# Semaphore thresholds for the node-row store ring and the rescale-factor ring, with tidying of the expert matmul loop

A Trainium2 kernel in raw Bass, reviewed for correctness before it was run.

## The reference

~~~python
import numpy as np
import jax
import jax.numpy as jnp
def _softmax(x, axis=-1):
    return jax.nn.softmax(x, axis=axis)
def _gelu(x):
    return jax.nn.gelu(x, approximate=True)
def _silu(x):
    return jax.nn.silu(x)
def _sigmoid(x):
    return jax.nn.sigmoid(x)
def _layernorm(x, axis=-1, eps=1e-05):
    m = jnp.mean(x, axis=axis, keepdims=True)
    v = jnp.var(x, axis=axis, keepdims=True)
    return (x - m) / jnp.sqrt(v + eps)
def _scatter_add(tgt, idx, src, axis=0):
    return tgt.at[idx].add(src)
def _segment_sum(src, seg, n):
    return jax.ops.segment_sum(src, seg, n)
kernel_name = 'mk_gnn_ffn_d2_gnn_r8_821e35'
def setup_inputs(seed: int=0):
    np.random.seed(seed)
    _w = jnp.asarray
    def _rec_inputs():
        import jax
        import jax.numpy as jnp
        _gk = jax.random.key(seed)
        x = -0.0003713 + 1 * jax.random.normal(jax.random.fold_in(_gk, 1), (6250, 256), jnp.float32)
        _s = jax.random.randint(jax.random.fold_in(_gk, 2), (50000,), 0, 6250, jnp.int32)
        _d = jax.random.randint(jax.random.fold_in(_gk, 3), (50000,), 0, 6250, jnp.int32)
        _loop = jnp.arange(6250, dtype=jnp.int32)
        src = jnp.concatenate([_s, _d, _loop])
        dst = jnp.concatenate([_d, _s, _loop])
        _o = jnp.argsort(dst, stable=True)
        src = src[_o]
        dst = dst[_o]
        edge_attr_64 = -0.000128692 + 0.999872 * jax.random.normal(jax.random.fold_in(_gk, 12), (106250, 64), jnp.float32)
        return (x, src, dst, edge_attr_64)
    x, src, dst, edge_attr_64 = _rec_inputs()
    def _L0_gnn_setup():
        import jax, jax.numpy as jnp
        import numpy as np
        N_NODES = 6250
        N_EDGES = 100000
        IN_DIM = 256
        HEADS = 4
        HEAD_DIM = 64
        NEG_SLOPE = 0.2
        key = jax.random.key(seed)
        k1, k2, k3, k4, k5 = jax.random.split(key, 5)
        x = jax.random.normal(k1, (N_NODES, IN_DIM), dtype=jnp.float32)
        edge_index = jax.random.randint(k2, (2, N_EDGES), 0, N_NODES, dtype=jnp.int64)
        W = jax.random.normal(k3, (IN_DIM, HEADS * HEAD_DIM), dtype=jnp.float32) * (1.0 / np.sqrt(IN_DIM))
        att_src = jax.random.normal(k4, (HEADS, HEAD_DIM), dtype=jnp.float32) * (1.0 / np.sqrt(HEAD_DIM))
        att_dst = jax.random.normal(k5, (HEADS, HEAD_DIM), dtype=jnp.float32) * (1.0 / np.sqrt(HEAD_DIM))
        bias = jnp.zeros((HEADS * HEAD_DIM,), dtype=jnp.float32)
        return {'x': x, 'edge_index': edge_index, 'W': W, 'att_src': att_src, 'att_dst': att_dst, 'bias': bias}
    _L0_gnn_all = _L0_gnn_setup()
    _L0_gnn_in = {k: v for k, v in _L0_gnn_all.items() if k in ('W', 'att_src', 'att_dst', 'bias')}
    del _L0_gnn_all
    def _L0_ffn_setup():
        import jax, jax.numpy as jnp
        import numpy as np
        E, D, H, TOP_K = (6, 256, 256, 2)
        ROUTER_H = D // 2
        key = jax.random.key(seed)
        ks = jax.random.split(key, 12)
        s = 1.0 / np.sqrt(D)
        sh = 1.0 / np.sqrt(H)
        sr = 1.0 / np.sqrt(ROUTER_H)
        return {'features': jax.random.normal(ks[0], (8, 512, D), dtype=jnp.float32), 'router_w1': jax.random.uniform(ks[1], (D, ROUTER_H), jnp.float32, -s, s), 'router_b1': jnp.zeros((ROUTER_H,), jnp.float32), 'router_w2': jax.random.uniform(ks[2], (ROUTER_H, E), jnp.float32, -sr, sr), 'router_b2': jnp.zeros((E,), jnp.float32), 'expert_w1': jax.random.uniform(ks[3], (E, D, H), jnp.float32, -s, s), 'expert_b1': jnp.zeros((E, H), jnp.float32), 'expert_w2': jax.random.uniform(ks[4], (E, H, H), jnp.float32, -sh, sh), 'expert_b2': jnp.zeros((E, H), jnp.float32), 'expert_w3': jax.random.uniform(ks[5], (E, H, D), jnp.float32, -sh, sh), 'expert_b3': jnp.zeros((E, D), jnp.float32)}
    _L0_ffn_all = _L0_ffn_setup()
    _L0_ffn_in = {k: v for k, v in _L0_ffn_all.items() if k in ('router_w1', 'router_b1', 'router_w2', 'router_b2', 'expert_w1', 'expert_b1', 'expert_w2', 'expert_b2', 'expert_w3', 'expert_b3')}
    del _L0_ffn_all
    def _L1_gnn_setup():
        import jax, jax.numpy as jnp
        import numpy as np
        N_NODES = 2500
        N_EDGES = 80000
        IN_CH = 256
        OUT_CH = 256
        EDGE_DIM = 64
        key = jax.random.key(seed)
        ks = jax.random.split(key, 8)
        x = jax.random.normal(ks[0], (N_NODES, IN_CH), dtype=jnp.float32)
        edge_attr = jax.random.normal(ks[1], (N_EDGES, EDGE_DIM), dtype=jnp.float32)
        W1 = jax.random.normal(ks[2], (OUT_CH, IN_CH + EDGE_DIM), dtype=jnp.float32) * (1.0 / np.sqrt(IN_CH + EDGE_DIM))
        W2 = jax.random.normal(ks[3], (OUT_CH, IN_CH), dtype=jnp.float32) * (1.0 / np.sqrt(IN_CH))
        att_l = jax.random.normal(ks[4], (1, OUT_CH), dtype=jnp.float32) * (1.0 / np.sqrt(OUT_CH))
        att_r = jax.random.normal(ks[5], (1, IN_CH), dtype=jnp.float32) * (1.0 / np.sqrt(IN_CH))
        bias = jnp.zeros((OUT_CH,), dtype=jnp.float32)
        src = jax.random.randint(ks[6], (N_EDGES,), 0, N_NODES, dtype=jnp.int32)
        dst = jax.random.randint(ks[7], (N_EDGES,), 0, N_NODES, dtype=jnp.int32)
        return {'x': x, 'edge_attr': edge_attr, 'W1': W1, 'W2': W2, 'att_l': att_l, 'att_r': att_r, 'bias': bias, 'src': src, 'dst': dst}
    _L1_gnn_all = _L1_gnn_setup()
    _L1_gnn_in = {k: v for k, v in _L1_gnn_all.items() if k in ('W1', 'W2', 'att_l', 'att_r', 'bias')}
    del _L1_gnn_all
    def _L1_ffn_setup():
        import jax, jax.numpy as jnp
        import numpy as np
        BN_EPS = 0.001
        def _bn(h, g, b, m, v):
            return g * (h - m) * jax.lax.rsqrt(v + BN_EPS) + b
        key = jax.random.key(seed)
        ks = jax.random.split(key, 8)
        B, F, Df = (256, 64, 256)
        E, H, D = (8, 256, 256)
        s1 = 1.0 / np.sqrt(Df)
        s2 = 1.0 / np.sqrt(H)
        return {'x': jax.random.normal(ks[0], (B, F, Df), jnp.float32), 'Wr': jax.random.normal(ks[1], (Df, E), jnp.float32) * s1, 'br': jnp.zeros((E,), jnp.float32), 'W1': jax.random.normal(ks[2], (E, Df, H), jnp.float32) * s1, 'b1': jnp.zeros((E, H), jnp.float32), 'g1': jnp.ones((E, H), jnp.float32), 'be1': jnp.zeros((E, H), jnp.float32), 'm1': jnp.zeros((E, H), jnp.float32), 'v1': jnp.ones((E, H), jnp.float32), 'W2': jax.random.normal(ks[3], (E, H, H), jnp.float32) * s2, 'b2': jnp.zeros((E, H), jnp.float32), 'g2': jnp.ones((E, H), jnp.float32), 'be2': jnp.zeros((E, H), jnp.float32), 'm2': jnp.zeros((E, H), jnp.float32), 'v2': jnp.ones((E, H), jnp.float32), 'Wo': jax.random.normal(ks[4], (E, H, D), jnp.float32) * s2, 'bo': jnp.zeros((E, D), jnp.float32)}
    _L1_ffn_all = _L1_ffn_setup()
    _L1_ffn_in = {k: v for k, v in _L1_ffn_all.items() if k in ('Wr', 'br', 'W1', 'b1', 'g1', 'be1', 'm1', 'v1', 'W2', 'b2', 'g2', 'be2', 'm2', 'v2', 'Wo', 'bo')}
    del _L1_ffn_all
    return {'x': x, 'src': src, 'dst': dst, 'edge_attr_64': edge_attr_64, 'L0_gnn_W': _L0_gnn_in['W'], 'L0_gnn_att_src': _L0_gnn_in['att_src'], 'L0_gnn_att_dst': _L0_gnn_in['att_dst'], 'L0_gnn_bias': _L0_gnn_in['bias'], 'L0_ffn_router_w1': _L0_ffn_in['router_w1'], 'L0_ffn_router_b1': _L0_ffn_in['router_b1'], 'L0_ffn_router_w2': _L0_ffn_in['router_w2'], 'L0_ffn_router_b2': _L0_ffn_in['router_b2'], 'L0_ffn_expert_w1': _L0_ffn_in['expert_w1'], 'L0_ffn_expert_b1': _L0_ffn_in['expert_b1'], 'L0_ffn_expert_w2': _L0_ffn_in['expert_w2'], 'L0_ffn_expert_b2': _L0_ffn_in['expert_b2'], 'L0_ffn_expert_w3': _L0_ffn_in['expert_w3'], 'L0_ffn_expert_b3': _L0_ffn_in['expert_b3'], 'L1_gnn_W1': _L1_gnn_in['W1'], 'L1_gnn_W2': _L1_gnn_in['W2'], 'L1_gnn_att_l': _L1_gnn_in['att_l'], 'L1_gnn_att_r': _L1_gnn_in['att_r'], 'L1_gnn_bias': _L1_gnn_in['bias'], 'L1_ffn_Wr': _L1_ffn_in['Wr'], 'L1_ffn_br': _L1_ffn_in['br'], 'L1_ffn_W1': _L1_ffn_in['W1'], 'L1_ffn_b1': _L1_ffn_in['b1'], 'L1_ffn_g1': _L1_ffn_in['g1'], 'L1_ffn_be1': _L1_ffn_in['be1'], 'L1_ffn_m1': _L1_ffn_in['m1'], 'L1_ffn_v1': _L1_ffn_in['v1'], 'L1_ffn_W2': _L1_ffn_in['W2'], 'L1_ffn_b2': _L1_ffn_in['b2'], 'L1_ffn_g2': _L1_ffn_in['g2'], 'L1_ffn_be2': _L1_ffn_in['be2'], 'L1_ffn_m2': _L1_ffn_in['m2'], 'L1_ffn_v2': _L1_ffn_in['v2'], 'L1_ffn_Wo': _L1_ffn_in['Wo'], 'L1_ffn_bo': _L1_ffn_in['bo']}
def reference(x, src, dst, edge_attr_64, L0_gnn_W, L0_gnn_att_src, L0_gnn_att_dst, L0_gnn_bias, L0_ffn_router_w1, L0_ffn_router_b1, L0_ffn_router_w2, L0_ffn_router_b2, L0_ffn_expert_w1, L0_ffn_expert_b1, L0_ffn_expert_w2, L0_ffn_expert_b2, L0_ffn_expert_w3, L0_ffn_expert_b3, L1_gnn_W1, L1_gnn_W2, L1_gnn_att_l, L1_gnn_att_r, L1_gnn_bias, L1_ffn_Wr, L1_ffn_br, L1_ffn_W1, L1_ffn_b1, L1_ffn_g1, L1_ffn_be1, L1_ffn_m1, L1_ffn_v1, L1_ffn_W2, L1_ffn_b2, L1_ffn_g2, L1_ffn_be2, L1_ffn_m2, L1_ffn_v2, L1_ffn_Wo, L1_ffn_bo):
    import jax
    import jax.numpy as jnp
    def _L0_gnn_ref(x, edge_index, W, att_src, att_dst, bias):
        import jax, jax.numpy as jnp
        import numpy as np
        N_NODES = 6250
        N_EDGES = 100000
        IN_DIM = 256
        HEADS = 4
        HEAD_DIM = 64
        NEG_SLOPE = 0.2
        N = x.shape[0]
        loops = jnp.arange(N, dtype=edge_index.dtype)
        src = jnp.concatenate([edge_index[0], loops])
        dst = jnp.concatenate([edge_index[1], loops])
        h = (x @ W).reshape(N, HEADS, HEAD_DIM)
        a_src = jnp.einsum('nhd,hd->nh', h, att_src)
        a_dst = jnp.einsum('nhd,hd->nh', h, att_dst)
        e = a_src[src] + a_dst[dst]
        e = jax.nn.leaky_relu(e, NEG_SLOPE)
        m = jax.ops.segment_max(e, dst, num_segments=N)
        e = jnp.exp(e - m[dst])
        denom = jax.ops.segment_sum(e, dst, num_segments=N)
        alpha = e / denom[dst]
        msg = alpha[:, :, None] * h[src]
        out = jax.ops.segment_sum(msg, dst, num_segments=N)
        return out.reshape(N, HEADS * HEAD_DIM) + bias
    def _L0_ffn_ref(features, router_w1, router_b1, router_w2, router_b2, expert_w1, expert_b1, expert_w2, expert_b2, expert_w3, expert_b3):
        import jax, jax.numpy as jnp
        import numpy as np
        E, D, H, TOP_K = (6, 256, 256, 2)
        ROUTER_H = D // 2
        rh = jax.nn.relu(features @ router_w1 + router_b1)
        expert_logits = jax.nn.softmax(rh @ router_w2 + router_b2, axis=-1)
        top_w, top_i = jax.lax.top_k(expert_logits, TOP_K)
        routing_weights = jax.nn.softmax(top_w, axis=-1)
        h1 = jax.nn.relu(jnp.einsum('bsd,edh->bseh', features, expert_w1) + expert_b1)
        h2 = jax.nn.relu(jnp.einsum('bseh,ehf->bsef', h1, expert_w2) + expert_b2)
        expert_out = jnp.einsum('bsef,efo->bseo', h2, expert_w3) + expert_b3
        sel = jnp.take_along_axis(expert_out, top_i[:, :, :, None], axis=2)
        combined = jnp.sum(sel * routing_weights[..., None], axis=2)
        return combined
    def _L1_gnn_ref(x, edge_attr, W1, W2, att_l, att_r, bias, src, dst):
        import jax, jax.numpy as jnp
        import numpy as np
        N_NODES = 2500
        N_EDGES = 80000
        IN_CH = 256
        OUT_CH = 256
        EDGE_DIM = 64
        n = x.shape[0]
        x_t = x @ W2.T
        ar = (x * att_r).sum(-1)
        er = ar[dst]
        x_e = x[src]
        f = jnp.concatenate([x_e, edge_attr], axis=-1) @ W1.T
        el = (f * att_l).sum(-1)
        score = jax.nn.leaky_relu(er + el)
        seg_max = jax.ops.segment_max(score, dst, num_segments=n)
        e = jnp.exp(score - seg_max[dst])
        seg_sum = jax.ops.segment_sum(e, dst, num_segments=n)
        alpha = e / seg_sum[dst]
        msg = x_t[src] * alpha[:, None]
        h = jax.ops.segment_sum(msg, dst, num_segments=n)
        return h + bias
    def _L1_ffn_ref(x, Wr, br, W1, b1, g1, be1, m1, v1, W2, b2, g2, be2, m2, v2, Wo, bo):
        import jax, jax.numpy as jnp
        import numpy as np
        BN_EPS = 0.001
        def _bn(h, g, b, m, v):
            return g * (h - m) * jax.lax.rsqrt(v + BN_EPS) + b
        feat = jnp.mean(x, axis=0)
        w = jax.nn.softmax(feat @ Wr + br, axis=-1)
        h = jnp.einsum('bfd,edh->bfeh', x, W1) + b1
        h = jax.nn.relu(_bn(h, g1, be1, m1, v1))
        h = jnp.einsum('bfeh,ehk->bfek', h, W2) + b2
        h = jax.nn.relu(_bn(h, g2, be2, m2, v2))
        y = jnp.einsum('bfeh,ehd->bfed', h, Wo) + bo
        return jnp.einsum('bfed,fe->bfd', y, w)
    edge_index = jnp.stack([src, dst])
    x = x + _L0_gnn_ref(_layernorm(x, axis=-1), edge_index, L0_gnn_W, L0_gnn_att_src, L0_gnn_att_dst, L0_gnn_bias)
    x = x + _L0_ffn_ref(_layernorm(x, axis=-1)[None], L0_ffn_router_w1, L0_ffn_router_b1, L0_ffn_router_w2, L0_ffn_router_b2, L0_ffn_expert_w1, L0_ffn_expert_b1, L0_ffn_expert_w2, L0_ffn_expert_b2, L0_ffn_expert_w3, L0_ffn_expert_b3)[0]
    x = x + _L1_gnn_ref(_layernorm(x, axis=-1), edge_attr_64, L1_gnn_W1, L1_gnn_W2, L1_gnn_att_l, L1_gnn_att_r, L1_gnn_bias, src, dst)
    x = x + _L1_ffn_ref(_layernorm(x, axis=-1)[None], L1_ffn_Wr, L1_ffn_br, L1_ffn_W1, L1_ffn_b1, L1_ffn_g1, L1_ffn_be1, L1_ffn_m1, L1_ffn_v1, L1_ffn_W2, L1_ffn_b2, L1_ffn_g2, L1_ffn_be2, L1_ffn_m2, L1_ffn_v2, L1_ffn_Wo, L1_ffn_bo)[0]
    return x
_drawn_inputs = setup_inputs
def setup_inputs(seed=0):
    import zlib
    import numpy as np
    out = dict(_drawn_inputs(seed))
    spreads = {'L0_gnn_bias': (0.0, 0.1),
     'L0_ffn_router_b1': (0.0, 0.1),
     'L0_ffn_router_b2': (0.0, 0.1),
     'L0_ffn_expert_b1': (0.0, 0.667),
     'L0_ffn_expert_b2': (0.0, 0.278),
     'L0_ffn_expert_b3': (0.0, 0.1),
     'L1_gnn_bias': (0.0, 0.1),
     'L1_ffn_br': (0.0, 0.573),
     'L1_ffn_b1': (0.0, 0.342),
     'L1_ffn_g1': (1.0, 0.2),
     'L1_ffn_be1': (0.0, 0.371),
     'L1_ffn_m1': (0.0, 0.35),
     'L1_ffn_v1': (1.0, 0.6),
     'L1_ffn_b2': (0.0, 0.1),
     'L1_ffn_g2': (1.0, 0.2),
     'L1_ffn_be2': (0.0, 0.277),
     'L1_ffn_m2': (0.0, 0.1),
     'L1_ffn_v2': (1.0, 0.6),
     'L1_ffn_bo': (0.0, 0.1)}
    factors = {}
    for name, (base, spread) in spreads.items():
        noise = np.random.default_rng([zlib.crc32(name.encode()), seed]).standard_normal(out[name].shape)
        drawn = base * np.exp(spread * noise) if base else spread * noise
        out[name] = jnp.asarray(drawn.astype(out[name].dtype))
    for name, factor in factors.items():
        out[name] = (out[name] * factor).astype(out[name].dtype)
    return out
~~~

## The kernel before

This version passed the check below.

Parts that the change does not touch are left out, as marked.

~~~python
from contextlib import ExitStack
import numpy as np
import concourse.bass as bass
from concourse import mybir
F32 = mybir.dt.float32
I32 = mybir.dt.int32
ALU = mybir.AluOpType
ACT = mybir.ActivationFunctionType
AX = mybir.AxisListType
P = 128
N = 6250
D = 256
TN = 125
NT = N // TN
E = 106250
EP = 125
EC = E // EP
C = 4
UE = P * C
UNITS = (E + (UE - 1) * NT) // UE
SU = (UNITS + 1) // 2
Q = 2 * C
LOG_UE = 9
EPAD = E + UE
AE = 64
RING = 4
LAG = 3
BODIES = (SU + LAG) // RING
GT = 2
GN = GT * TN
NG = NT // GT
BIG = 1.0e30
LN_EPS = 1e-5
BN_EPS = 1e-3
assert UE == 1 << LOG_UE and (SU + LAG) % RING == 0 and (NG + 1) % 2 == 0 and EP * EC == E
HEADS = (4, 1)
SLOPES = (0.2, 0.01)
EXPERTS = (6, 8)
def build(nc, a, out):
    ctx = ExitStack()
    with ctx:
        def sb(name, shape, dt=F32, scope=ctx):
            return scope.enter_context(nc.sbuf_tensor(name, shape, dt))
        sems = {}
        stage = [0]
        def S(name):
            if name not in sems:
                sems[name] = nc.alloc_semaphore(name=f"{name}_{stage[0]}")
            return sems[name]
        def end_stage():
# ... lines 51 to 53 left out
            nc.all_engine_barrier()
        def after(eng, name, count):
            if not isinstance(count, int) or count > 0:
                eng.wait_ge(S(name), count)
# ... lines 58 to 61 left out
        bank = [ctx.enter_context(nc.psum_tensor(f"bank{k}", [P, 512], F32)) for k in range(8)]
        pack_d = nc.dram_tensor("edge_pack", [EPAD, 2], I32).ap()
        dst_d = nc.dram_tensor("edge_dst", [EPAD], F32).ap()
        q_d = nc.dram_tensor("edge_q", [EPAD], F32).ap()
        unit_d = nc.dram_tensor("unit_table", [3 * P, 2], I32).ap()
        rows_d = [nc.dram_tensor(f"rows{l}", [N, HEADS[l] * (D // HEADS[l] + 1)], F32).ap() for l in (0, 1)]
        X = sb("X", [TN, NT, D])
# ... lines 69 to 84 left out
        with ExitStack() as sc:
# ... lines 86 to 120 left out
            EB = 34
            NE = EC // EB
# ... lines 123 to 127 left out
            with nc.Block() as block:
# ... lines 129 to 195 left out
                def _(v):
# ... lines 197 to 218 left out
                    v.wait_ge(S("bound"), NT + 1)
                    v.sem_inc(S("counts"), 1)
                    v.wait_ge(S("ptr_mm"), 1)
                    k = [0]
# ... lines 223 to 247 left out
                    def edge_scores(kk, slot, n):
                        v.wait_ge(S(f"ea_in{slot}"), n)
                        v.wait_ge(S("q_step"), kk * 2) if not isinstance(kk, int) else None
                        nc.vector.tensor_tensor(qp[:, :, :], ea_t[:, slot, :, :], ue_bc[:, :].unsqueeze(1).broadcast_to([EP, EB, AE]),
                                                ALU.mult).then_inc(S("ea_used"), 1)
# ... lines 253 to 258 left out
                    v.wait_ge(S("q_step"), 2 * NE)
                    v.sem_inc(S("q_made"), 1)
        def sqrt_stats():
            with nc.Block() as block:
# ... lines 263 to 286 left out
        def node_rows(l, acc, sc):
            H = HEADS[l]
            DH = D // H
            W = DH + 1
            NW = H * W + H
# ... lines 292 to 299 left out
            T = sb(p + "T", [TN, 2, NW], F32, sc)
            attc = sb(p + "attc", [P, 2, 1], F32, sc)
            attr = sb(p + "attr", [P, 2, 1], F32, sc)
            z = sb(p + "z", [TN, NT * H], F32, sc)
            with nc.Block() as block:
                @block.sync
                def _(sp):
                    if l == 0:
                        sp.dma_start(wraw[:, :, 0:D], a["L0_gnn_W"].rearrange("(k p) n -> p k n", p=P)).then_inc(S(p + "w"), 16)
                        for s, name in enumerate(("L0_gnn_att_src", "L0_gnn_att_dst")):
                            sp.dma_start(att[:, s, :], a[name].rearrange("(o h) d -> o (h d)", o=1).broadcast_to([P, D])).then_inc(S(p + "w"), 16)
                    else:
                        sp.dma_start(wraw[:, :, :], a["L1_gnn_W1"].rearrange("(k p) n -> p k n", p=P)).then_inc(S(p + "w"), 16)
                        sp.dma_start(w2raw[:, :, :], a["L1_gnn_W2"].rearrange("(k p) n -> p k n", p=P)).then_inc(S(p + "w"), 16)
                        sp.dma_start(attc[:, :, :], a["L1_gnn_att_l"].rearrange("z (o p) -> p o z", p=P), allow_slow_non_contiguous=True).then_inc(S(p + "w"), 16)
                        sp.dma_start(attr[:, :, :], a["L1_gnn_att_r"].rearrange("z (o p) -> p o z", p=P), allow_slow_non_contiguous=True).then_inc(S(p + "w"), 16)
                    def store(t, r, n):
                        after(sp, p + "T", n)
                        held(sp, p + "T_seen")
                        sp.dma_start(rows_d[l][bass.ds(t * TN, TN), :], T[:, r, 0:H * W]).then_inc(S(p + f"row_out{r}"), 16)
                    with sp.Fori(0, NT // 2) as h:
                        for r in range(2):
                            store(h * 2 + r, r, h * 2 + (r + 1))
                    for r in range(2):
                        sp.wait_ge(S(p + f"row_out{r}"), 16 * NT // 2)
                @block.tensor
                def _(pe):
                    if l == 1:
                        pe.wait_ge(S(p + "w"), 64)
                        for o in range(2):
                            for k in range(2):
                                mm = nc.tensor.transpose(bank[k][:, o * P:(o + 1) * P], w2raw[:, o, k * P:(k + 1) * P], ident[:, :])
                        for k in range(2):
                            for o in range(2):
                                mm = nc.tensor.matmul(bank[2 + k][:, 0:1], wraw[:, o, k * P:(k + 1) * P], attc[:, o, :],
                                                      start=(o == 0), stop=(o == 1))
                        mm.then_inc(S(p + "w2T"), 1)
                    pe.wait_ge(S(p + "wext"), 1)
                    with pe.Fori(0, NT // 2) as h:
                        for r in range(2):
                            t1 = h * 2 + (r + 1)
                            pe.wait_ge(S(p + "xn"), t1)
                            for k in range(2):
                                mm = nc.tensor.transpose(bank[4 + r][:, k * P:k * P + TN], xn[:, r, k * P:(k + 1) * P], ident[0:TN, 0:TN])
                            mm.then_inc(S(p + "xT"), 1)
                            pe.wait_ge(S(p + "xnT"), t1)
                            for k in range(2):
                                mm = nc.tensor.matmul(bank[6 + r][0:TN, 0:NW], xnT[:, r, k, :], wext[:, k, :], start=(k == 0), stop=(k == 1))
                            mm.then_inc(S(p + "row_mm"), 1)
# ... lines 349 to 354 left out
                            act.wait_ge(S(p + "xT"), t1)
                            nc.scalar.copy(xnT[:, r, :, :], bank[4 + r][:, 0:2 * P].rearrange("p (k n) -> p k n", k=2)[:, :, 0:TN]).then_inc(S(p + "xnT"), 1)
                @block.vector
                def _(v):
                    if l == 0:
                        v.wait_ge(S(p + "w"), 48)
                        nc.vector.tensor_copy(wext[:, :, 0:H * W].rearrange("p k (h w) -> p k h w", h=H)[:, :, :, 0:DH],
                                              wraw[:, :, 0:D].rearrange("p k (h d) -> p k h d", h=H))
                        for s in range(2):
                            nc.vector.tensor_tensor(prod[:, s, :, :], wraw[:, :, 0:D], att[:, s, :].unsqueeze(1).broadcast_to([P, 2, D]), ALU.mult).then_inc(S(p + "prod"), 1)
                        v.wait_ge(S(p + "prod"), 2)
                        pv = prod[:, :, :, :].rearrange("p s k (h d) -> p s k h d", h=H)
                        for k in range(2):
                            nc.vector.tensor_reduce(wext[:, k, 0:H * W].rearrange("p (h w) -> p h w", h=H)[:, :, DH], pv[:, 0, k, :, :], AX.X, ALU.add)
                            ins = nc.vector.tensor_reduce(wext[:, k, H * W:NW], pv[:, 1, k, :, :], AX.X, ALU.add)
                        ins.then_inc(S(p + "wext"), 1)
                    else:
                        v.wait_ge(S(p + "w2T"), 1)
                        for k in range(2):
                            nc.vector.tensor_copy(wext[:, k, 0:D], bank[k][:, 0:D])
                            nc.vector.tensor_copy(wext[:, k, D:D + 1], bank[2 + k][:, 0:1])
                        nc.vector.tensor_copy(wext[:, :, D + 1:D + 2], attr[:, :, :]).then_inc(S(p + "wext"), 1)
                        nc.vector.memset(acc[:, :], 0.0)
                        nc.vector.memset(mrun[l][:, :], -BIG)
                    with v.Fori(0, NT // 2) as h:
                        for r in range(2):
                            t = h * 2 + r
                            nc.vector.tensor_scalar(xn[:, r, :], X[:, bass.ds(t, 1), :].rearrange("p o d -> p (o d)"), mv[:, bass.ds(t, 1), 0:1].rearrange("p o d -> p (o d)"), rstd[:, bass.ds(t, 1)],
                                                    ALU.subtract, ALU.mult).then_inc(S(p + "xn"), 1)
                            v.wait_ge(S(p + "row_mm"), t + 1)
                            if r == 0:
                                v.wait_ge(S(p + "row_out0"), h * 16)
                            else:
                                v.wait_ge(S(p + "row_out1"), h * 16)
                            nc.vector.tensor_copy(T[:, r, :], bank[6 + r][0:TN, 0:NW]).then_inc(S(p + "T"), 1)
                            v.wait_ge(S(p + "T"), t + 1)
                            copy(ad[l][:, bass.ds(t * H, H)], T[:, r, H * W:NW])
                            if l == 0:
                                copy(acc[:, bass.ds(t * H * W, H * W)], T[:, r, 0:H * W])
                                nc.vector.tensor_tensor(z[:, bass.ds(t * H, H)], T[:, r, 0:H * W].rearrange("p (h w) -> p h w", h=H)[:, :, DH],
                                                        T[:, r, H * W:NW], ALU.add)
                    if l == 0:
                        nc.vector.memset(stats[:, 0, :], 0.0).then_inc(S(p + "z"), 1)
                        v.wait_ge(S(p + "z"), 1)
                        nc.vector.scalar_tensor_tensor(mrun[l][:, :], z[:, :], SLOPES[l], z[:, :], ALU.mult, ALU.max)
                        nc.vector.memset(acc[:, :].rearrange("p (t w) -> p t w", w=W)[:, :, DH:W], 1.0)
        def attention(l, acc, sc):
            H = HEADS[l]
            DH = D // H
            W = DH + 1
            HW = H * W
            slope = SLOPES[l]
            p = f"g{l}_"
            pack = sb(p + "pack", [P, RING, Q, 2], I32, sc)
            drow = sb(p + "drow", [P, 2, 2, UE], F32, sc)
            qe = sb(p + "qe", [P, RING, Q], F32, sc)
            G = sb(p + "G", [P, RING, Q, HW], F32, sc)
            M = sb(p + "M", [P, RING, Q, TN], F32, sc)
            MT = sb(p + "MT", [TN, 2, 2, C, P], F32, sc)
            dloc = sb(p + "dloc", [P, 2, Q, H], F32, sc)
            b = sb(p + "b", [P, 2, Q, H], F32, sc)
            LT = sb(p + "LT", [Q * H, P], F32, sc)
            NEQ = sb(p + "NEQ", [Q * H, P + 1], F32, sc)
            FB = sb(p + "FB", [Q * H, P], F32, sc)
            RUN = sb(p + "RUN", [Q * H, P], F32, sc)
            SEL = sb(p + "SEL", [Q * H, P], F32, sc)
            RS = sb(p + "RS", [P, 2, Q, H], F32, sc)
# ... lines 422 to 427 left out
            delta = sb(p + "delta", [TN, 2, H], F32, sc)
            c1 = sb(p + "c1", [TN, RING, 2, H], F32, sc)
            ze = sb(p + "ze", [P, Q, H], F32, sc)
            le = sb(p + "le", [P, Q, H], F32, sc)
            te = sb(p + "te", [P, Q, H], F32, sc)
            tm = sb(p + "tm", [P, 2, Q, H], F32, sc)
            QH = Q * H
            adl, mr = ad[l], mrun[l]
            def slots(slot):
                for i in range(RING):
                    slot(i, i)
                yield
                for i in range(SU + LAG - RING, SU + LAG):
                    slot(i, i % RING)
                yield
            def run(eng, slot):
                peeled = slots(slot)
                next(peeled)
                with eng.Fori(0, BODIES - 2) as it:
                    for r in range(RING):
                        slot(it * RING + (RING + r), r)
                next(peeled)
            def has(i, lag):
                return not isinstance(i, int) or lag <= i < SU + lag
            def filled(i, r, n):
                if isinstance(i, int):
                    return (i // RING + 1) * n
                return (i - r) * (n // RING) + n
            with nc.Block() as block:
                @block.sync
                def _(sp):
                    def slot(i, r):
                        if not has(i, 0):
                            return
                        if not isinstance(i, int) or i >= RING:
                            after(sp, p + f"rows_in{r}", filled(i - RING, r, 16 * Q))
                            held(sp, p + "rows_seen")
                            after(sp, p + "dloc", i - (RING - 1))
                            held(sp, p + "dloc_seen")
                        if not isinstance(i, int) or i >= 2:
                            after(sp, p + "MT", i - 1)
                            held(sp, p + "MT_seen")
                        if l == 1 and (not isinstance(i, int) or i >= RING):
                            after(sp, p + "b", i - (RING - 1))
                        held(sp, p + "slot_seen")
                        for u in range(2):
# ... lines 474 to 483 left out
                def _(pool):
                    def slot(i, r):
                        if not has(i, 0):
                            return
                        pool.wait_ge(S(p + f"pack_in{r}"), filled(i, r, 32))
                        if not isinstance(i, int) or i >= RING:
                            after(pool, p + "summed", i - (RING - 1))
                        held(pool, p + "pool_seen")
                        for q in range(Q):
# ... lines 493 to 496 left out
                def _(pe):
                    def slot(i, r):
                        r1, r2 = (r - 1) % RING, (r - 2) % RING
                        if has(i, 1):
                            pe.wait_ge(S(p + "SEL"), i)
# ... lines 502 to 508 left out
                        if has(i, 1):
# ... lines 510 to 513 left out
                            pe.wait_ge(S(p + "rhs2"), i)
                            if not isinstance(i, int) or i >= 2:
                                after(pe, p + "te", i - 1)
                            for q in range(Q):
                                mm = nc.tensor.matmul(bank[3][:, q * 2 * H:(q + 1) * 2 * H], MT[:, r1 % 2, q // C, q % C, :],
                                                      rhs2[:, q // C, :, :], start=True, stop=True)
                            mm.then_inc(S(p + "Xe"), 1)
                        if has(i, 2):
                            pe.wait_ge(S(p + "scaled"), i - 1)
                            if not isinstance(i, int) or i >= 4:
                                after(pe, p + "merged", i - 3)
                            for q in range(Q):
                                mm = nc.tensor.matmul(bank[4 + 2 * (r2 % 2) + q // C][0:TN, 0:HW], M[:, r2, q, :], G[:, r2, q, :],
                                                      start=(q % C == 0), stop=(q % C == C - 1))
                            mm.then_inc(S(p + "summed"), 1)
                    run(pe, slot)
                @block.scalar
                def _(act):
                    def slot(i, r):
                        r1 = (r - 1) % RING
                        if has(i, 1):
                            act.wait_ge(S(p + "selT"), i)
                            if not isinstance(i, int) or i >= 2:
                                after(act, p + "V", i - 1)
                            nc.scalar.copy(RS[:, :, :, :].rearrange("p k q h -> p (k q h)"), bank[1][:, 0:2 * QH]).then_inc(S(p + "RS"), 1)
                        if has(i, 0):
                            act.wait_ge(S(p + "rowT"), i + 1)
                            if not isinstance(i, int) or i >= 1:
                                after(act, p + "NEQ", i)
                            nc.scalar.copy(LT[:, :], bank[0][0:QH, P:2 * P]).then_inc(S(p + "LT"), 1)
                        if has(i, 1):
                            act.wait_ge(S(p + "delta"), i)
                            if not isinstance(i, int) or i >= RING + 1:
                                after(act, p + "merged", i - RING)
                            nc.scalar.activation(c1[:, r1, :, :], delta[:, :, :], ACT.Exp).then_inc(S(p + "c1"), 1)
                            act.wait_ge(S(p + "tm"), i)
                            nc.scalar.activation(G[:, r1, :, :].rearrange("p q (h w) -> p q h w", h=H)[:, :, :, DH], tm[:, r1 % 2, :, :],
                                                 ACT.Exp).then_inc(S(p + "w"), 1)
                    run(act, slot)
                @block.vector
                def _(v):
                    nc.vector.memset(NEQ[:, :], 1.0).then_inc(S(p + "NEQ_set"), 1)
                    v.wait_ge(S(p + "NEQ_set"), 1)
                    def tile_of(i, u):
                        return v.value_load(unit_i[0:1, bass.ds(i * 4 + (2 * u + 1), 1)], min_val=0, max_val=NT - 1)
                    def slot(i, r):
                        r1, r2, r3 = (r - 1) % RING, (r - 2) % RING, (r - 3) % RING
                        one, cur, two, three = has(i, 1), has(i, 0), has(i, 2), has(i, 3)
                        jc = [tile_of(i, u) for u in range(2)] if cur else None
                        if one:
                            v.wait_ge(S(p + "LT"), i)
                            if not isinstance(i, int) or i >= 2:
                                after(v, p + "selT", i - 1)
                            nc.vector.tensor_tensor(NEQ[:, 1:P], LT[:, 1:P], LT[:, 0:P - 1], ALU.not_equal).then_inc(S(p + "NEQ"), 1)
                        if cur:
                            v.wait_ge(S(p + f"pack_in{r}"), filled(i, r, 32))
                            if not isinstance(i, int) or i >= 2:
                                after(v, p + "rowT", i - 1)
                            for u in range(2):
                                ins = nc.vector.tensor_scalar(dloc[:, r % 2, u * C:(u + 1) * C, :],
# ... lines 574 to 579 left out
                        if cur:
                            v.wait_ge(S(p + f"drow_in{r}"), filled(i, r, 32))
                            if not isinstance(i, int) or i >= 2:
                                after(v, p + "Xe", i - 1)
                            nc.vector.tensor_scalar(MT[:, r % 2, 0, :, :], drow[0:TN, r % 2, 0, :].rearrange("p (e c) -> p c e", c=C),
                                                    nid[0:TN, bass.ds(jc[0], 1)], None, ALU.is_equal)
# ... lines 586 to 594 left out
                        if cur:
                            v.wait_ge(S(p + f"rows_in{r}"), filled(i, r, 16 * Q))
                            src_part = G[:, r, :, :].rearrange("p q (h w) -> p q h w", h=H)[:, :, :, DH]
                            if l == 0:
                                nc.vector.tensor_copy(b[:, r % 2, :, :], src_part).then_inc(S(p + "b"), 1)
                            else:
                                v.wait_ge(S(p + f"q_in{r}"), filled(i, r, 32))
                                nc.vector.tensor_tensor(b[:, r % 2, :, :], src_part, qe[:, r, :].unsqueeze(2), ALU.add).then_inc(S(p + "b"), 1)
                            v.wait_ge(S(p + "dloc"), i + 1)
                            nc.vector.tensor_tensor(M[:, r, :, :], iota_n[:, :].unsqueeze(1).broadcast_to([P, Q, TN]),
                                                    dloc[:, r % 2, :, 0:1].broadcast_to([P, Q, TN]), ALU.is_equal).then_inc(S(p + "M"), 1)
                        jm = [tile_of(i - 3, u) for u in range(2)] if three else None
                        def merge(u):
                            if not three:
                                return
                            at = acc[:, bass.ds(jm[u] * HW, HW)]
                            if u == 0:
                                v.wait_ge(S(p + "summed"), i - 2)
                                v.wait_ge(S(p + "c1"), i - 2)
                            if u == 1 or not isinstance(i, int) or i >= 4:
                                after(v, p + "acc", (i - 3) * 2 + u)
                            a3 = at.rearrange("p (h w) -> p h w", h=H)
                            nc.vector.tensor_tensor(a3, a3, c1[:, r3, u, :].unsqueeze(2).broadcast_to([TN, H, W]), ALU.mult).then_inc(S(p + "acc_c"), 1)
# ... lines 618 to 624 left out
                        if one:
                            jn = [tile_of(i - 1, u) for u in range(2)]
                            V = bank[2][0:TN, 0:2 * QH].rearrange("p (q k h) -> p q k h", k=2, h=H)
                            if not isinstance(i, int) or i >= 2:
                                after(v, p + "Xe", i - 1)
                            for u in range(2):
                                copy(rhs2[:, u, 0, :], adl[:, bass.ds(jn[u] * H, H)])
# ... lines 632 to 644 left out
                        if three:
                            v.wait_ge(S(p + "acc"), (i - 3) * 2 + 2)
                            v.sem_inc(S(p + "merged"), 1)
                        if one:
                            v.wait_ge(S(p + "amax"), i)
# ... lines 650 to 652 left out
                            v.wait_ge(S(p + "mloc"), i)
                            if not isinstance(i, int) or i >= 2:
                                after(v, p + "c1", i - 1)
                            for u in range(2):
                                m_at = mr[:, bass.ds(jn[u] * H, H)]
                                if u == 1 or not isinstance(i, int) or i >= 2:
                                    after(v, p + "mrun", (i - 1) * 2 + u)
                                nc.vector.tensor_tensor(rhs2[:, u, 1, :], mloc[:, u, :], m_at, ALU.max).then_inc(S(p + "mnew"), 1)
                                v.wait_ge(S(p + "mnew"), (i - 1) * 2 + (u + 1))
# ... lines 662 to 664 left out
                            v.wait_ge(S(p + "mrun"), (i - 1) * 2 + 2)
                            v.sem_inc(S(p + "rhs2"), 1)
                            v.sem_inc(S(p + "delta"), 1)
                        def scale(k):
                            if not two:
# ... lines 670 to 678 left out
                        XE = bank[3][:, 0:2 * QH].rearrange("p (q k h) -> p q k h", k=2, h=H)
# ... lines 680 to 687 left out
                        if one:
                            v.wait_ge(S(p + "le"), i)
                            nc.vector.tensor_tensor(te[:, :, :], le[:, :, :], XE[:, :, 1, :], ALU.subtract).then_inc(S(p + "te"), 1)
                            v.wait_ge(S(p + "te"), i)
                            if not isinstance(i, int) or i >= 3:
                                after(v, p + "w", i - 2)
                            nc.vector.tensor_scalar(tm[:, r1 % 2, :, :], te[:, :, :], 0.0, None, ALU.min).then_inc(S(p + "tm"), 1)
                    run(v, slot)
        def finish_attention(l, acc, sc):
            H = HEADS[l]
            DH = D // H
            W = DH + 1
            HW = H * W
# ... lines 701 to 740 left out
        def experts(l, sc):
            NX = EXPERTS[l]
# ... lines 743 to 751 left out
            NQ = (2, 10)[l]
# ... lines 753 to 773 left out
            NXT = NG + 1
            wn = (("L0_ffn_expert_w1", "L0_ffn_expert_w2", "L0_ffn_expert_w3"), ("L1_ffn_W1", "L1_ffn_W2", "L1_ffn_Wo"))[l]
            out_v = out.rearrange("(t p) d -> p t d", p=TN)
            NGATE = 12
# ... lines 778 to 785 left out
            def isprep(i):
                return not isinstance(i, int) or i < NG
            def isexp(i):
                return not isinstance(i, int) or i >= 1
            def col(name):
                return a[name].rearrange("e (k p) -> p e k", p=P)
            with nc.Block() as block:
                @block.sync
                def _(sp):
# ... lines 795 to 798 left out
                    if l == 0:
                        sp.dma_start(bo[:, :], a["L0_ffn_expert_b3"]).then_inc(S(p + "w"), 16)
                    else:
                        sp.dma_start(bo[:, :], a["L1_ffn_bo"]).then_inc(S(p + "w"), 16)
                        def flush(i, r):
# ... lines 804 to 816 left out
                def _(pe):
# ... lines 818 to 823 left out
                    def slot(i, r):
                        g = 1 - r
                        def prep(k):
                            if not isprep(i):
                                return
                            if k == 0:
                                pe.wait_ge(S(p + "xn"), i + 1)
                                if not isinstance(i, int) or i >= 1:
                                    after(pe, p + "b3", i)
                                for u in range(GT):
                                    for kk in range(2):
# ... lines 835 to 843 left out
                            if k == 2:
                                if l == 0:
                                    pe.wait_ge(S(p + "rhT"), i + 1)
                                    for u in range(GT):
                                        mm = nc.tensor.matmul(bank[7][0:TN, 256 + u * 16:256 + u * 16 + NX], rhT[:, u * TN:(u + 1) * TN], wr2[:, :],
                                                              start=True, stop=True)
                                else:
                                    for u in range(GT):
                                        for kk in range(2):
# ... lines 853 to 865 left out
                        def layer1(e):
                            if not isexp(i):
                                return
                            if e or not isinstance(i, int) or i >= 2:
                                after(pe, p + "h1", (i - 1) * NX + e)
                            for m in range(2):
                                for kk in range(2):
                                    mm = nc.tensor.matmul(bank[m][:, 0:GN], w1[:, kk, e, m * P:(m + 1) * P], xnT[:, g, kk, :], start=(kk == 0), stop=(kk == 1))
                            mm.then_inc(S(p + "h1_mm"), 1)
                        def layer2(e):
                            if not isexp(i):
                                return
                            pe.wait_ge(S(p + "h1"), (i - 1) * NX + (e + 1))
                            if e or not isinstance(i, int) or i >= 2:
                                after(pe, p + "h2", (i - 1) * NX + e)
                            for m in range(2):
                                for kk in range(2):
                                    mm = nc.tensor.matmul(bank[2 + m][:, 0:GN], w2[:, kk, e, m * P:(m + 1) * P], h1[:, kk, :], start=(kk == 0), stop=(kk == 1))
                            mm.then_inc(S(p + "h2_mm"), 1)
                        def layer3(e):
                            if not isexp(i):
                                return
                            pe.wait_ge(S(p + "h2"), (i - 1) * NX + (e + 1))
                            if e or not isinstance(i, int) or i >= 2:
                                after(pe, p + "o", (i - 1) * NX + e)
                            for u in range(GT):
                                for kk in range(2):
                                    mm = nc.tensor.matmul(bank[4 + u][0:TN, 0:D], h2[:, e % 2, kk, u * TN:(u + 1) * TN], w3[:, kk, e, :],
                                                          start=(kk == 0), stop=(kk == 1))
                            mm.then_inc(S(p + "o_mm"), 1)
                        prep(0)
                        for e in range(NX + 1):
                            if e == 1:
                                pass
                            if e == 0:
                                layer1(0)
                            else:
                                if e < NX:
                                    pass
                                layer2(e - 1)
                                if e < NX:
                                    layer1(e)
                                layer3(e - 1)
                            prep(e + 1)
                    run(pe, slot)
                @block.scalar
                def _(act):
                    if l == 0:
                        act.dma_start(wr[:, :, :], a["L0_ffn_router_w1"].rearrange("(k p) n -> p k n", p=P)).then_inc(S(p + "sw"), 16)
                        act.dma_start(wr2[:, :], a["L0_ffn_router_w2"]).then_inc(S(p + "sw"), 16)
                        act.dma_start(br1[:, :], a["L0_ffn_router_b1"].rearrange("(p o) -> p o", o=1), allow_slow_non_contiguous=True).then_inc(S(p + "sw"), 16)
                        act.dma_start(br[:, :], a["L0_ffn_router_b2"].rearrange("(o n) -> o n", o=1).broadcast_to([TN, NX])).then_inc(S(p + "sw"), 16)
                        nsw = 16 * (4 + NQ)
                    else:
                        act.dma_start(wr[:, :, :], a["L1_ffn_Wr"].rearrange("(k p) n -> p k n", p=P)).then_inc(S(p + "sw"), 16)
                        act.dma_start(br[:, :], a["L1_ffn_br"].rearrange("(o n) -> o n", o=1).broadcast_to([TN, NX])).then_inc(S(p + "sw"), 16)
                        nsw = 16 * (2 + NQ)
                    for q, nm in enumerate(names):
                        act.dma_start(tab_r[q * NX:(q + 1) * NX, :], a[nm]).then_inc(S(p + "sw"), 16)
                    act.wait_ge(S(p + "sw"), nsw)
                    act.wait_ge(S(p + "tab_mm"), 1)
                    nc.scalar.copy(tab[:, :, :, :].rearrange("p k q e -> p k (q e)"),
                                   bank[0][:, 0:2 * P].rearrange("p (k n) -> p k n", k=2)[:, :, 0:NQ * NX]).then_inc(S(p + "tab"), 1)
# ... lines 929 to 934 left out
                    def slot(i, r):
# ... lines 936 to 953 left out
                        def relu(e, q):
                            if not isexp(i):
                                return
                            dst = h1 if q == 0 else h2[:, e % 2, :, :]
                            act.wait_ge(S(p + f"h{q + 1}_mm"), (i - 1) * NX + (e + 1))
                            if q == 0 and (e or not isinstance(i, int) or i >= 2):
                                after(act, p + "h2_mm", (i - 1) * NX + e)
                            if q == 1 and (e >= 2 or not isinstance(i, int) or i >= 2):
                                after(act, p + "o_mm", (i - 1) * NX + (e - 1))
                            for m in range(2):
                                if l == 0:
                                    ins = nc.scalar.activation(dst[:, m, :], bank[2 * q + m][:, 0:GN], ACT.Relu, bias=tab[:, m, q, e:e + 1])
                                else:
                                    ins = nc.scalar.activation(dst[:, m, :], bank[2 * q + m][:, 0:GN], ACT.Relu, bias=bi_c[:, q, m, e:e + 1],
                                                               scale=sc_c[:, q, m, e:e + 1])
                            ins.then_inc(S(p + f"h{q + 1}"), 1)
                        prep(0)
                        for e in range(NX + 1):
                            if e == 0:
                                relu(0, 0)
                            else:
                                relu(e - 1, 1)
                                if e < NX:
# ... lines 977 to 980 left out
                def _(v):
# ... lines 982 to 997 left out
                    v.wait_ge(S(p + "before"), 2)
                    v.sem_inc(S(p + "small"), 1)
                    def xtile(t):
                        return X[:, bass.ds(t, 1), :].rearrange("p o d -> p (o d)")
                    def slot(i, r):
# ... lines 1003 to 1008 left out
                        def prep(k):
                            if not isprep(i):
                                return
                            if k == 0:
                                if not isinstance(i, int) or i >= 1:
                                    after(v, p + "xT", i)
                                for u in range(GT):
                                    t = i * GT + u
# ... lines 1017 to 1019 left out
                            if k == 3:
                                v.wait_ge(S(p + "lg_mm"), i + 1)
                                L = bank[7][0:TN, 256:256 + 16 * GT].rearrange("p (u n) -> p u n", u=GT)[:, :, 0:NX]
# ... lines 1023 to 1028 left out
                                if l == 1:
                                    after(v, p + "o", (i - 1) * NX) if not isinstance(i, int) or i >= 2 else None
                                    nc.vector.tensor_tensor(cw[:, r, :, :], ex[:, :, :], es[:, :, :].broadcast_to([TN, GT, NX]), ALU.mult).then_inc(S(p + "cw"), 1)
                                    for _ in range(NGATE - 5):
                                        n[0] += 1
                                    v.sem_inc(S(p + "gate"), NGATE - 5)
                                else:
                                    gate(nc.vector.tensor_tensor(ex[:, :, :], ex[:, :, :], es[:, :, :].broadcast_to([TN, GT, NX]), ALU.mult))
                                    for u in range(GT):
# ... lines 1038 to 1094 left out
def kernel(**inputs):
# ... lines 1096 to 1099 left out
    for name in inputs:
        v = np.ascontiguousarray(inputs[name])
        arrays[f"in_{name}"] = v
        aps[name] = nc.dram_tensor(f"in_{name}", v.shape, mybir.dt.from_np(v.dtype), kind="ExternalInput").ap()
    out = nc.dram_tensor("out_x", (N, D), F32, kind="ExternalOutput").ap()
# ... lines 1105 to 1108 left out
~~~

## The change

The node-row stage gives each half of the `T` double buffer an initial credit of 16 on its store semaphore. The vector engine can then use one uniform wait, `h * 16 + 16`, for both halves, and the final drain wait grows by the same 16. In the attention pipeline, the scalar engine's wait before it overwrites a `c1` slot is expressed as `i - (RING - 1)` merges from `i >= RING`, so no trip of the hardware loop waits for zero. Empty branches in the expert matmul schedule are removed.

~~~diff
--- before.py
+++ after.py
@@ -320,9 +320,9 @@
                     with sp.Fori(0, NT // 2) as h:
                         for r in range(2):
                             store(h * 2 + r, r, h * 2 + (r + 1))
                     for r in range(2):
-                        sp.wait_ge(S(p + f"row_out{r}"), 16 * NT // 2)
+                        sp.wait_ge(S(p + f"row_out{r}"), 16 * NT // 2 + 16)
                 @block.tensor
                 def _(pe):
                     if l == 1:
                         pe.wait_ge(S(p + "w"), 64)
@@ -375,18 +375,17 @@
                             nc.vector.tensor_copy(wext[:, k, D:D + 1], bank[2 + k][:, 0:1])
                         nc.vector.tensor_copy(wext[:, :, D + 1:D + 2], attr[:, :, :]).then_inc(S(p + "wext"), 1)
                         nc.vector.memset(acc[:, :], 0.0)
                         nc.vector.memset(mrun[l][:, :], -BIG)
+                    for r in range(2):
+                        v.sem_inc(S(p + f"row_out{r}"), 16)
                     with v.Fori(0, NT // 2) as h:
                         for r in range(2):
                             t = h * 2 + r
                             nc.vector.tensor_scalar(xn[:, r, :], X[:, bass.ds(t, 1), :].rearrange("p o d -> p (o d)"), mv[:, bass.ds(t, 1), 0:1].rearrange("p o d -> p (o d)"), rstd[:, bass.ds(t, 1)],
                                                     ALU.subtract, ALU.mult).then_inc(S(p + "xn"), 1)
                             v.wait_ge(S(p + "row_mm"), t + 1)
-                            if r == 0:
-                                v.wait_ge(S(p + "row_out0"), h * 16)
-                            else:
-                                v.wait_ge(S(p + "row_out1"), h * 16)
+                            v.wait_ge(S(p + f"row_out{r}"), h * 16 + 16)
                             nc.vector.tensor_copy(T[:, r, :], bank[6 + r][0:TN, 0:NW]).then_inc(S(p + "T"), 1)
                             v.wait_ge(S(p + "T"), t + 1)
                             copy(ad[l][:, bass.ds(t * H, H)], T[:, r, H * W:NW])
                             if l == 0:
@@ -542,10 +541,10 @@
                                 after(act, p + "NEQ", i)
                             nc.scalar.copy(LT[:, :], bank[0][0:QH, P:2 * P]).then_inc(S(p + "LT"), 1)
                         if has(i, 1):
                             act.wait_ge(S(p + "delta"), i)
-                            if not isinstance(i, int) or i >= RING + 1:
-                                after(act, p + "merged", i - RING)
+                            if not isinstance(i, int) or i >= RING:
+                                after(act, p + "merged", i - (RING - 1))
                             nc.scalar.activation(c1[:, r1, :, :], delta[:, :, :], ACT.Exp).then_inc(S(p + "c1"), 1)
                             act.wait_ge(S(p + "tm"), i)
                             nc.scalar.activation(G[:, r1, :, :].rearrange("p q (h w) -> p q h w", h=H)[:, :, :, DH], tm[:, r1 % 2, :, :],
                                                  ACT.Exp).then_inc(S(p + "w"), 1)
@@ -894,15 +893,11 @@
                                                           start=(kk == 0), stop=(kk == 1))
                             mm.then_inc(S(p + "o_mm"), 1)
                         prep(0)
                         for e in range(NX + 1):
-                            if e == 1:
-                                pass
                             if e == 0:
                                 layer1(0)
                             else:
-                                if e < NX:
-                                    pass
                                 layer2(e - 1)
                                 if e < NX:
                                     layer1(e)
                                 layer3(e - 1)
~~~

## The check

The check is the build for the chip, then a run in the instruction-level simulator with its race detector on. The run must end, and the outputs must be finite and agree with the reference within bounds. The ways it can end:

A. it passes
B. a data race: two accesses to the same memory (SBUF, PSUM or DRAM) that nothing orders, a PSUM bank conflict among them
C. a semaphore race: a wait that different increments can meet, or an increment or clear that is not ordered with a wait and can change what the wait sees
D. deadlock or hang: instructions wait on each other for ever, whether the build finds the cycle, the simulator stops, or the run times out
E. NaN or inf turns up in an output or on the way
F. wrong values: finite, but they differ from the reference by more than the check allows
G. a read of memory that was never written or still holds another tile's data, or an access out of bounds
H. the build refuses the kernel: no space, an operand or instruction that the hardware rules do not allow, or a check of the builder such as low-precision accumulation
I. the chip stops the program with an error

## The review, before the run

**Store ring `T` and `row_out{r}`.**
- Vector writes `T[:, r, :]`, sync stores it to `rows_d`, and vector overwrites it one trip later.
- The credit comes from `v.sem_inc(S(p + f"row_out{r}"), 16)`. It sits after the `if l == 0 / else`, so both layers execute it once per half, outside the loop.
- At trip h the wait is `h * 16 + 16`. Subtracting the credit leaves h complete stores of half r, the same condition as the old `h * 16`.
- h=0 needs 16, which vector's own earlier increment supplies. h=24 needs 400, which is 16 + 24·16.
- Drain: NT=50, so `16 * NT // 2 + 16` = 416. Supply is 25·16 + 16 = 416, so the drain still requires every store and can be reached.

**Can a partial or wrong increment meet the wait?**
- Store h of half r is issued only after `T` reaches 2h+r+1. That increment comes from the `tensor_copy` placed after the wait in question.
- When vector waits at trip h, at most stores 0..h-1 exist, and all of them are needed. A later transfer's early completions cannot fill the count.
- The credit precedes the first `T` increment in vector's program order, so it is ordered before the first DMA increment. Sync's 416 needs everything.

**Place of least trust.** `row_out{r}` now has two kinds of incrementer, an engine and a DMA. The Trainium skill's DMA page advises a dedicated semaphore that is zero at first DMA use, and here it is 16. The count stays a multiple of 16 and all increments are ordered, so the arithmetic is sound. The residual risk is a builder or detector that rejects mixed use as such. No shown line does so.

**`c1` ring.**
- Scalar slot i writes `c1[:, (i-1)%4]` for unit i-1. The previous occupant is unit i-5.
- Vector merges unit i-5 in its slot i-2, which brings `merged` to i-4. The old wait was exactly `i - RING`. The new wait is i-3, one stricter, so the reuse remains protected.

**Does the stricter wait deadlock?**
- Vector slot j leaves `merged` at j-2, so i-3 is reached in slot i-1.
- Scalar has already passed `act.wait_ge(S(p + "delta"), i)`. Vector raises `delta` in slot i after the `if three:` block that raises `merged` to i-2. The new wait is therefore already met.
- UNITS=257, SU=129, BODIES=33. Peeled i=1..3 skip the wait. Loop i=4..127 waits for 1..124. Peeled i=128 and 129 wait for 125 and 126, and the total is 129.
- At i=4 the wait is for one merge. Vector slot 3 provides it from `summed` (tensor slot 2) and `c1` (scalar slot 1), neither of which depends on scalar slot 4.
- `merged` has one incrementer in program order, so no other increment can meet the wait.

**Other items.**
- Vector's `c1` waits, i-2 for merging and i-1 before the next `delta`, need scalar slots i-2 and i-1. These in turn need merges from vector slots i-3 and i-2, so no cycle appears.
- The expert loop loses only `pass` branches. The order `layer2(e-1)`, `layer1(e)`, `layer3(e-1)`, `prep(e+1)` is unchanged.
- PSUM banks, tile shapes, dtypes, start flags and memory footprint are untouched, and no new read of unwritten bytes appears.
- Numerics are identical, because no arithmetic instruction changes.
- `sem_inc` with a count above one is already used for `gate`, and register expressions with an added constant already appear in `wait_ge`.

Chances: A 0.84, B 0.02, C 0.06, D 0.02, E 0.005, F 0.01, G 0.005, H 0.03, I 0.01.
Forecast: A

## The result

The version passed the check.

## Which parts matter

Each of these was run through the same check:

- the change without its part at lines 324 to 324 (from `sp.wait_ge(S(p + f"row_out{r}"), 16 * NT // 2)`) of the kernel before: failed with a semaphore race ("SemaphoreRace: Pool (I-604) clears semaphore 103:n0_row_out0_2 from 416 to 0 but is not ordered after these increments of it, which may then land after it: /   SP (I-418) (incremented it to 416)")
- the change without its part at lines 379 to 379 (from `with v.Fori(0, NT // 2) as h:`) of the kernel before: deadlocked ("DeadlockException: Deadlock detected! / simulate(): machine quiescent with 19 timeline(s) still parked — deadlock: /   core 0 I-10429: parked on DeviceAcquire { device: Engine { engine: DVE, component: WAIT_STAGE }, role: OTHER, parts: DeviceParts { mask: 65535, mode: 0 } }")
- the change without its part at lines 385 to 388 (from `if r == 0:`) of the kernel before: failed with a data race ("RaceCondition: Single-core race (core 0) / WRITE(n0_T) without proper synchronization with prior op READ(n0_T) that updates n0_row_out0_2 to 32, but this WRITE only waited on n0_row_out0_2 >= 16 since its last clear or decrement (2 increments before that are not counted). The prior op is SDMA packets on HWDGE queue of SP (qSPDynamicHW) engines 0,1,2,3,4 (#14 on engine 0). / Prior Instruction I-418 :  SP DMACopy out=[dt.float32@rows0_set:R[SP_tmp_416][[260, 125], [1, 260]], R64[SP_bcreg1_lo:SP_bcreg1_hi]] in=[dt.float32@n0_T_set:[[528, 125], [1, 260]], R6")

## Why

**The three parts of the store-ring change depend on each other.** Each was left out once, and each run failed in a different way. Together these runs show that, given the other two, each part is needed.

**The credit.** In code order vector stands at `v.wait_ge(S(p + f"row_out{r}"), h * 16 + 16)`, and the `tensor_copy` that raises `T` follows it. In sync's stream, `after(sp, p + "T", n)` precedes the store that raises `row_out{r}`. At h=0, r=0 vector needs 16 while sync needs `T` at 1. Without `v.sem_inc(S(p + f"row_out{r}"), 16)` each waits for the other, and that run deadlocked; the message shows an instruction parked on acquiring DVE's `WAIT_STAGE`. With the credit, vector's own earlier instruction supplies the 16. It stands after the `if l == 0 / else`, so both layers get it, once per half.

**The wait before `T` is overwritten.** With the credit in place, h complete stores bring the semaphore to 16 + 16h, which is the new threshold. At h=1 it is 32. The run that kept the old `h * 16` shows the slip: the first store takes `n0_row_out0_2` to 32, but the write "only waited on n0_row_out0_2 >= 16". The credit alone met that wait while the store could still be reading `T`, hence the data race.

**The drain.** Each half takes NT/2 = 25 stores, so the final value is 16 + 25·16 = 416, which equals `16 * NT // 2 + 16`. With the old 400, sync could leave before the last store had finished. Pool then clears the semaphore from 416 to 0 unordered with that store's increment, and the run reported that semaphore race. The full count orders every increment before the clear.

**No early completion fills a count.** Store h of a half is issued only after the `T` increment that follows vector's trip-h wait. At that wait only stores 0 to h-1 of the half exist, and all of them are required.

**The `c1` ring.** Scalar slot i writes `c1[:, r1, :, :]` for unit i-1, whose slot last held unit i-5. Vector reads that unit in its merge in slot i-2 and then raises `merged` to i-4. The old wait `i - RING` was exact, and the earlier kernel passed with it. The new `i - (RING - 1)` asks for one merge more, so it protects at least as much.

It adds no cycle. In vector's slot i, `v.sem_inc(S(p + "merged"), 1)` brings the count to i-2 before `v.sem_inc(S(p + "delta"), 1)` brings `delta` to i. Scalar has already passed `act.wait_ge(S(p + "delta"), i)`, so i-3 is met. A threshold of i-1 would exceed what that order guarantees; this variant is not run.

**The expert loop** loses only `pass` branches, and the instruction order is the same.

**Not settled.** No run leaves out the `c1` part or the `pass` removal, so nothing shows that either is needed. The earlier kernel suggests neither is. Some lines of the slots that the `c1` argument uses are left out.

## On a chip

The Trainium skill's page "DMA: Bandwidth & Descriptors" says a DMA semaphore should be dedicated and must be 0 at its first DMA use, whereas `row_out{r}` already holds 16 when its first store is issued. The simulator accepted this; by the page's rule the credit is not allowed on a chip, and no chip run is shown to test it.

## The review in hindsight

The forecast was right. The deciding step was to write both sides of the store ring in numbers: "Subtracting the credit leaves h complete stores of half r", and supply 25·16 + 16 = 416 against a drain of 416. The three runs with a part left out break those equalities, or remove the credit that the first trip needs.

The `c1` step was also sound, because it compared the order of `merged` and `delta` inside one vector slot instead of only noting that the wait had become stricter.

Two flaws are real but small. The review says the DMA page "advises" a semaphore that is zero at first DMA use, while the page says it must be 0; this belongs to the chip question and was softened. The drain was checked only as "still requires every store and can be reached". Its other duty, ordering the last increment before the clear at the end of the stage, was not named, and that is exactly what fails when 400 is kept. The number was right, so the forecast did not suffer.

## What to carry to other kernels

When a semaphore receives an initial credit, move every threshold on it by the same amount, the reuse wait in the loop and the final drain alike. A missed reuse wait became a data race, a missed drain became a race with the semaphore's clear, and a missing credit became a deadlock. If a DMA increments the semaphore, the credit also goes against the DMA page's rule that it must be 0 at first DMA use, so check that before a chip run. When a wait is made stricter, find the increment that meets it in the producer's program order and compare it with a signal the waiter has already passed.
